# A change to a kernel

A Trainium2 kernel in Tile for eight cores. Each change is traced through the code before it is run; then its result is given, and at the end why.

## The inputs

From the reference program:

~~~python
kernel_name = 'mk_adaln_d1_jaxref_r4_969ac7'
_drawn_inputs = setup_float32
def setup_float32(seed: int=0):
    np.random.seed(seed)
    _w = jnp.asarray
    def _L0_attn_setup():
        import jax, jax.numpy as jnp
        import numpy as np
        HIDDEN = 512
        NUM_HEADS = 16
        HEAD_DIM = HIDDEN // NUM_HEADS
        RANK = 64
        BATCH = 1
        SEQ = 512
        key = jax.random.key(0)
        k1, k2, k3, k4, k5 = jax.random.split(key, 5)
        s_in = 0.02
        return {'hidden_states': jax.random.normal(k1, (BATCH, SEQ, HIDDEN), jnp.float32), 'Wq': jax.random.normal(k2, (RANK, HIDDEN), jnp.float32) * s_in, 'Wk': jax.random.normal(k3, (RANK, HIDDEN), jnp.float32) * s_in, 'Wv': jax.random.normal(k4, (HIDDEN, HIDDEN), jnp.float32) * s_in, 'Wo': jax.random.normal(k5, (HIDDEN, HIDDEN), jnp.float32) * s_in}
    _L0_attn_in = _L0_attn_setup()
    def _L0_ffn_setup():
        import math
        import jax, jax.numpy as jnp
        import numpy as np
        DIM = 512
        RANK = 8
        B, T = (4, 1024)
        def _orthogonal(key, n):
            a = jax.random.normal(key, (n, n), dtype=jnp.float32)
            q, r = jnp.linalg.qr(a)
            q = q * jnp.sign(jnp.diagonal(r))[None, :]
            return q
        key = jax.random.key(0)
        kx, kf = jax.random.split(key)
        x = jax.random.normal(kx, (B, T, DIM), dtype=jnp.float32)
        fkeys = jax.random.split(kf, RANK)
        factors = jnp.stack([_orthogonal(fkeys[r], DIM) * (r + 1) ** (-0.5) for r in range(RANK)])
        bias = jnp.zeros((DIM,), dtype=jnp.float32)
        return {'x': x, 'factors': factors, 'bias': bias}
    _L0_ffn_in = _L0_ffn_setup()
    _L0_c = _w((lambda *s: np.random.randn(*s).astype(np.float32) * 0.05)(4, 512))
    _L0_wmod = _w((lambda *s: np.random.randn(*s).astype(np.float32) * 0.05)(512, 6 * 512) * 512 ** (-0.5))
    _d = {'L0_attn_hidden_states': _L0_attn_in['hidden_states'], 'L0_attn_Wq': _L0_attn_in['Wq'], 'L0_attn_Wk': _L0_attn_in['Wk'], 'L0_attn_Wv': _L0_attn_in['Wv'], 'L0_attn_Wo': _L0_attn_in['Wo'], 'L0_ffn_factors': _L0_ffn_in['factors'], 'L0_ffn_bias': _L0_ffn_in['bias'], 'L0_c': _L0_c, 'L0_wmod': _L0_wmod}
    _x0 = _d['L0_attn_hidden_states']
    _d['L0_attn_hidden_states'] = jax.random.normal(jax.random.fold_in(jax.random.key(0), 1), (4, 1024, 512), dtype=_x0.dtype)
    del _x0
    return _d
def setup_float32(seed=0):
    import zlib
    import numpy as np
    out = dict(_drawn_inputs(seed))
    spreads = {'L0_ffn_bias': (0.0, 0.877)}
    factors = {'L0_attn_Wq': 7.96, 'L0_attn_Wk': 7.449, 'L0_attn_Wv': 7.243, 'L0_attn_Wo': 7.234}
    for name, (base, spread) in spreads.items():
        noise = np.random.default_rng([zlib.crc32(name.encode()), seed]).standard_normal(out[name].shape)
        drawn = base * np.exp(spread * noise) if base else spread * noise
        out[name] = jnp.asarray(drawn.astype(out[name].dtype))
    for name, factor in factors.items():
        out[name] = (out[name] * factor).astype(out[name].dtype)
    return out
def setup_inputs():
    return {k: jnp.asarray(v).astype(jnp.bfloat16) for k, v in setup_float32(0).items()}
~~~

## The kernel

This version passes the check below.

~~~python
from concourse import bass, mybir
from concourse.libnrt import (
    PhysicalAddress,
    get_dma_mask_from_physical,
    logical_to_physical_core_id,
)
from concourse.kernels.custom_comms.operand import DstId, remote_transfer
from concourse.masks import make_identity
F32 = mybir.dt.float32
BF16 = mybir.dt.bfloat16
F16 = mybir.dt.float16
ALU = mybir.AluOpType
ACTF = mybir.ActivationFunctionType
ET = mybir.EngineType
AX = mybir.AxisListType
P = 128
D = 512
EPS = 1e-5
MAX_SCALE = 64.0
def input_shard_spec():
    cores = ("core_a", "core_b", "hbm")
    return {
        "L0_attn_hidden_states": (("core_a", "core_b"), "hbm", None),
        "L0_attn_Wo": (("core_b", "hbm"), None),
        "L0_ffn_factors": (None, ("core_b", "hbm"), None),
        "L0_wmod": (None, cores),
    }
class Route:
    def __init__(self, arm):
        self.arm = arm
        self.rank = arm.logical % 8
        self.first = arm.logical - self.rank
    def phys(self, rank):
        return logical_to_physical_core_id(self.first + rank, self.arm.node_id_4)
    def mask(self, rank):
        return get_dma_mask_from_physical(self.arm.pa.phys, self.phys(rank))
    def mask_between(self, src, dst):
        return get_dma_mask_from_physical(self.phys(src), self.phys(dst))
    def dst(self, rank):
        pa = PhysicalAddress.from_phys(self.phys(rank))
        return DstId(rid=pa.rid, pnc=pa.pnc)
    def die_masks(self):
        first = self.rank - self.rank % 4
        taken, res = 0, {}
        for k in sorted(
            range(first, first + 4), key=lambda k: (bin(self.mask(k)).count("1"), k)
        ):
            free = self.mask(k) & ~taken
            mine = [e for e in range(16) if free >> e & 1][:4]
            assert len(mine) == 4
            res[k] = sum(1 << e for e in mine)
            taken |= res[k]
        return res
def arms(tc, engines):
    for arm in tc.SwitchCoreId(engines, n=256):
        yield Route(arm)
def kernel(tc, ins, outs):
    nc = tc.nc
    with (
        tc.sbuf_pool(name="const", bufs=1) as cp,
        tc.sbuf_pool(name="work", bufs=2) as wp,
        tc.psum_pool(name="ps", bufs=1) as pp,
        tc.manual_schedule(
            engines={ET.PE, ET.Activation, ET.DVE, ET.Pool, ET.SP}
        ),
    ):
        build(tc, nc, ins, outs[0], cp, wp, pp)
def build(tc, nc, ins, out, cp, wp, pp):
    def ps(tag, shape, dt, name):
        return pp.tile(shape, dt, name=name, tag=tag)
    def sb(shape, dt, name):
        return cp.tile(shape, dt, name=name)
    c_sb = sb([4, D], BF16, "c_sb")
    x_sb = sb([P, 4, D], BF16, "x_sb")
    wm_sb = sb([P, 4, 384], BF16, "wm_sb")
    wqk_sb = sb([P, D], BF16, "wqk_sb")
    wo_sb = sb([P, D], BF16, "wo_sb")
    wv_sb = sb([P, 4, D], BF16, "wv_sb")
    f_sb = sb([P, 8, D], BF16, "f_sb")
    bias_sb = sb([P, D], BF16, "bias_sb")
    x_in = ins["L0_attn_hidden_states"]
    nc.scalar.dma_start(out=c_sb[:], in_=ins["L0_c"][:, :])
    nc.sync.dma_start(out=x_sb[:, 0, :], in_=x_in[0, 0:P, :])
    nc.sync.dma_start(
        out=wm_sb[:], in_=ins["L0_wmod"][:, :].rearrange("(t p) c -> p t c", p=P)
    )
    for t in range(1, 4):
        nc.sync.dma_start(out=x_sb[:, t, :], in_=x_in[0, t * P : (t + 1) * P, :])
    nc.sync.dma_start(out=wqk_sb[0:64, :], in_=ins["L0_attn_Wq"][:, :])
    nc.sync.dma_start(out=wqk_sb[64:128, :], in_=ins["L0_attn_Wk"][:, :])
    nc.sync.dma_start(out=wo_sb[:], in_=ins["L0_attn_Wo"][:, :])
    nc.sync.dma_start(
        out=wv_sb[:], in_=ins["L0_attn_Wv"][:, :].rearrange("(t p) d -> p t d", p=P)
    )
    id_b = sb([P, P], BF16, "id_b")
    id_h = sb([P, P], F16, "id_h")
    ones_row = sb([1, P], F16, "ones_row")
    ones_col = sb([P, 1], BF16, "ones_col")
    ones_sq = sb([P, P], BF16, "ones_sq")
    mhalf = sb([P, 4], F32, "mhalf")
    wake = sb([1, 1], F32, "wake")
    make_identity(nc, id_b[:])
    nc.vector.memset(wake[:], 0.0)
    nc.vector.memset(ones_row[:], 1.0)
    nc.vector.memset(ones_col[:], 1.0)
    nc.vector.memset(mhalf[:], -0.5)
    nc.vector.memset(ones_sq[:], 1.0)
    nc.scalar.activation(wake[:], wake[:], ACTF.Exp)
    nc.vector.tensor_copy(id_h[:], id_b[:])
    zeros = sb([P, D], BF16, "zeros")
    nc.vector.memset(zeros[:], 0.0)
    def spin(n):
        for _ in range(n):
            nc.tensor.matmul(idle_ps[:], lhsT=id_b[:], rhs=zeros[:], start=True, stop=True)
    def load_factors():
        nc.vector.memset(f_sb[0:1, :, 0:1], 0.0)
        for g in range(0, 8, 2):
            nc.sync.dma_start(
                out=f_sb[:, g : g + 2, :],
                in_=ins["L0_ffn_factors"][g : g + 2, :, :].rearrange("r d e -> d r e"),
            )
        nc.sync.dma_start(
            out=bias_sb[:], in_=ins["L0_ffn_bias"][:].unsqueeze(0).to_broadcast([P, D])
        )
    mrow = sb([1, 3072], F16, "mrow")
    grow = sb([1, 3072], BF16, "grow")
    wvo = sb([P, 4, 4, P], BF16, "wvo")
    fsum = sb([P, 4, D], BF16, "fsum")
    ka = [sb([65, D], F16, f"ka{h}") for h in range(2)]
    vp = [sb([P, 4, D], BF16, f"vp{h}") for h in range(2)]
    recv = sb([P, 8, 4, D], BF16, "recv")
    qa = sb([65, D], F16, "qa")
    for h in range(2):
        nc.vector.memset(ka[h][64:65, :], MAX_SCALE)
    idle_ps = ps("x", [P, D], F32, "idle_ps")
    shared = [mrow, grow, wvo, fsum, ka[1], vp[1], recv]
    with tc.collective(
        replica_groups=[list(range(8))], shared_outs=[s[:] for s in shared], sems=16
    ) as cc:
        s_mod, s_g, s_wvo, s_f, s_k = cc.sems[0:5]
        s_v = cc.sems[5:9]
        s_o = cc.sems[9:12]
        s_e = cc.sems[12:16]
        spin(4)
        ct_ps = ps("r", [P, 4, 4], BF16, "ct_ps")
        for t in range(4):
            nc.tensor.transpose(
                ct_ps[:, t, :], c_sb[:, t * P : (t + 1) * P], id_b[0:4, 0:4]
            )
        ce = sb([P, 4, 4], F32, "ce")
        sct = sb([P, 4, 4, 2], BF16, "sct")
        nc.scalar.activation(ce[:], ct_ps[:], ACTF.Exp, scale=-1.0)
        st = sb([P, 4, 6], F32, "st")
        ag = sb([P, 4, 2], F32, "ag")
        rstd = sb([P, 4], F32, "rstd")
        ve = sb([P, 4], F32, "ve")
        xn = sb([P, 4, D], F16, "xn")
        xt = sb([P, 4, D], F16, "xt")
        def stats(t):
            nc.vector.bn_stats(st[:, t, :], x_sb[:, t, :])
            nc.vector.bn_aggr(ag[:, t, :], st[:, t, :])
        def rsq(sl):
            nc.vector.tensor_scalar_add(ve[:, sl], ag[:, sl, 1], EPS)
            nc.gpsimd.tensor_tensor(
                out=rstd[:, sl], in0=ve[:, sl], in1=mhalf[:, sl], op=ALU.pow
            )
        def norm(t):
            nc.vector.tensor_scalar(
                out=xn[:, t, :], in0=x_sb[:, t, :], scalar1=ag[:, t, 0:1],
                scalar2=rstd[:, t : t + 1], op0=ALU.subtract, op1=ALU.mult,
            )
        def xpose(t, tag):
            tp = ps(tag, [P, 4, P], F16, f"tp{t}")
            for dt in range(4):
                nc.tensor.transpose(tp[:, dt, :], xn[:, t, dt * P : (dt + 1) * P], id_h[:])
            o = xt[:, :, t * P : (t + 1) * P]
            if t % 2:
                nc.vector.tensor_copy(o, tp[:])
            else:
                nc.scalar.copy(o, tp[:])
        stats(0)
        nc.vector.tensor_scalar_add(ce[:], ce[:], 1.0)
        nc.vector.reciprocal(ce[:], ce[:])
        for k in range(2):
            nc.vector.tensor_tensor(out=sct[:, :, :, k], in0=ct_ps[:], in1=ce[:], op=ALU.mult)
        spin(2)
        m_ps = ps("y", [8, 384], F32, "m_ps")
        for t in range(4):
            nc.tensor.matmul(
                m_ps[:], lhsT=sct[:, t, :, :].rearrange("p b k -> p (b k)"),
                rhs=wm_sb[:, t, :], start=t == 0, stop=t == 3,
            )
        spin(2)
        stats(1)
        rsq(slice(0, 2))
        mv = sb([8, 384], F16, "mv")
        mg = sb([8, 384], BF16, "mg")
        nc.scalar.copy(mv[:], m_ps[:])
        nc.scalar.copy(mg[:], m_ps[:])
        for src, dst, sem in ((mv, mrow, s_mod), (mg, grow, s_g)):
            inc = cc.remote_dma_broadcast_einops(
                dst[:], src[:], remote_sem=sem, rearrange="R S c -> S () (R c)"
            )
            cc.wait_inc(sem, inc, acquire=[dst[:]])
        stats(2)
        stats(3)
        load_factors()
        rsq(slice(2, 4))
        wqkt = sb([P, 4, P], BF16, "wqkt")
        wq_ps = ps("r", [P, 4, P], BF16, "wq_ps")
        for t in range(4):
            nc.tensor.transpose(wq_ps[:, t, :], wqk_sb[:, t * P : (t + 1) * P], id_b[:])
        nc.scalar.copy(wqkt[:], wq_ps[:])
        wot = sb([P, 4, P], BF16, "wot")
        wot_ps = ps("s", [P, 4, P], BF16, "wot_ps")
        for ft in range(4):
            nc.tensor.transpose(wot_ps[:, ft, :], wo_sb[:, ft * P : (ft + 1) * P], id_b[:])
        nc.scalar.copy(wot[:], wot_ps[:])
        norm(0)
        norm(1)
        wvo_ps = ps("y", [P, 4, P], F32, "wvo_ps")
        for dt in range(4):
            for ft in range(4):
                nc.tensor.matmul(
                    wvo_ps[:, dt, :], lhsT=wv_sb[:, ft, dt * P : (dt + 1) * P],
                    rhs=wot[:, ft, :], start=ft == 0, stop=ft == 3,
                )
        xpose(0, "t")
        norm(2)
        norm(3)
        one = ones_row[0:1, 0:1]
        mc_ps = ps("r", [P, 6, 4], F32, "mc_ps")
        for k, ch in enumerate((1, 4, 0, 3)):
            for t in range(4):
                o = ch * D + t * P
                nc.tensor.matmul(
                    mc_ps[:, k, t : t + 1], lhsT=mrow[0:1, o : o + P], rhs=one,
                    start=True, stop=True,
                )
        for k, ch in enumerate((2, 5)):
            for t in range(4):
                o = ch * D + t * P
                nc.tensor.matmul(
                    mc_ps[:, 4 + k, t : t + 1], lhsT=grow[0:1, o : o + P],
                    rhs=ones_col[0:1, :], start=True, stop=True,
                )
        xpose(1, "o")
        mcol = sb([P, 4, 4], F32, "mcol")
        msh = sb([P, 2, 4], F16, "msh")
        nc.vector.tensor_scalar_add(mcol[:, 0:2, :], mc_ps[:, 0:2, :], 1.0)
        nc.vector.tensor_copy(msh[:], mc_ps[:, 2:4, :])
        nc.vector.tensor_copy(mcol[:, 2:4, :], mc_ps[:, 2:4, :])
        gr = sb([P, 2, 4], F32, "gr")
        nc.vector.tensor_copy(gr[:], mc_ps[:, 4:6, :])
        wvo_my = sb([P, 4, P], BF16, "wvo_my")
        nc.scalar.copy(wvo_my[:], wvo_ps[:])
        def send(pairs):
            for rt in arms(tc, [ET.Pool]):
                for to, src, dst, sem in pairs:
                    if to == "die":
                        masks = rt.die_masks()
                    else:
                        masks = {rt.rank ^ 1: rt.mask(rt.rank ^ 1)}
                    cc.remote_dma_fused(
                        [
                            remote_transfer(
                                dst_ids=[rt.dst(k)], dma_engine_mask=masks[k],
                                remote_sem=sem.sem, src=src, dst=dst(rt),
                            )
                            for k in masks
                        ]
                    )
        send([("die", wvo_my[:], lambda rt: wvo[:, rt.rank % 4, :, :], s_wvo)])
        cc.wait_inc(s_wvo, 16, acquire=[wvo[:]])
        xpose(2, "x")
        xpose(3, "s")
        wqm = sb([P, 4, P], F16, "wqm")
        for t in range(4):
            if t % 2 == 0:
                nc.vector.tensor_scalar(
                    out=wqm[:, t, :], in0=wqkt[:, t, :], scalar1=mcol[:, 0, t : t + 1],
                    scalar2=None, op0=ALU.mult,
                )
            else:
                nc.scalar.mul(wqm[:, t, :], wqkt[:, t, :], mcol[:, 0, t : t + 1])
        qb_ps = ps("r", [P, 1], F32, "qb_ps")
        for t in range(4):
            nc.tensor.matmul(
                qb_ps[:], lhsT=wqkt[:, t, :], rhs=msh[:, 0, t : t + 1], start=t == 0, stop=t == 3
            )
        qb = sb([P, 1], F32, "qb")
        nc.vector.tensor_copy(qb[:], qb_ps[:])
        qk_ps = ps("y", [P, D], F32, "qk_ps")
        for dt in range(4):
            nc.tensor.matmul(
                qk_ps[:], lhsT=wqm[:, dt, :], rhs=xt[:, dt, :], start=dt == 0, stop=dt == 3
            )
        gs = sb([P, 2, 4], F32, "gs")
        gc = sb([P, 2, 4], F32, "gc")
        nc.vector.scalar_tensor_tensor(
            out=gc[:], in0=gr[:], scalar=-1.0, in1=gr[:], op0=ALU.mult, op1=ALU.max
        )
        nc.vector.tensor_scalar(
            out=gs[:], in0=gr[:], scalar1=0.0, scalar2=-0.5, op0=ALU.is_ge, op1=ALU.add
        )
        nc.vector.tensor_scalar(
            out=gc[:], in0=gc[:], scalar1=0.25, scalar2=2.0, op0=ALU.max, op1=ALU.mult
        )
        ht = sb([P, 4, D], F16, "ht")
        def mod(dt):
            nc.vector.tensor_scalar(
                out=ht[:, dt, :], in0=xt[:, dt, :], scalar1=mcol[:, 0, dt : dt + 1],
                scalar2=mcol[:, 2, dt : dt + 1], op0=ALU.mult, op1=ALU.add,
            )
        mod(0)
        nc.vector.tensor_tensor(out=gc[:], in0=gc[:], in1=gs[:], op=ALU.mult)
        g_bc = [sb([P, D], BF16, f"g_bc{k}") for k in range(2)]
        diag = [sb([P, 4, P], BF16, f"diag{k}") for k in range(2)]
        def diags(k, eng):
            for t in range(4):
                eng.tensor_scalar(
                    out=diag[k][:, t, :], in0=id_b[:], scalar1=gc[:, k, t : t + 1],
                    scalar2=None, op0=ALU.mult,
                )
        def spread(k):
            g_ps = ps("x", [P, 4, P], F32, f"g_ps{k}")
            nc.tensor.matmul(g_ps[:], lhsT=ones_sq[:], rhs=diag[k][:], start=True, stop=True)
            nc.scalar.copy(g_bc[k][:], g_ps[:].rearrange("p a b -> p (a b)"))
        nc.scalar.activation(
            ka[0][0:64, :], qk_ps[64:128, :], ACTF.Identity, bias=qb[64:128, :]
        )
        nc.vector.tensor_scalar(
            out=qa[0:64, :], in0=qk_ps[0:64, :], scalar1=qb[0:64, :], scalar2=None, op0=ALU.add
        )
        send([("peer", ka[0][0:64, :], lambda rt: ka[1][0:64, :], s_k)])
        cc.wait_inc(s_k, 16, acquire=[ka[1][0:64, :]])
        cbsb = sb([P, 4, P], F16, "cbsb")
        nc.gpsimd.tensor_scalar(
            out=cbsb[:, :, 0:64], in0=mcol[:, 1, :].unsqueeze(2).to_broadcast([P, 4, 64]),
            scalar1=1.0 / D, scalar2=None, op0=ALU.mult,
        )
        nc.gpsimd.tensor_copy(
            cbsb[:, :, 64:128], mcol[:, 3, :].unsqueeze(2).to_broadcast([P, 4, 64])
        )
        diags(0, nc.vector)
        for dt in range(1, 4):
            mod(dt)
        f_ps = ps("t", [P, D], F32, "f_ps")
        def factors(lo, hi):
            for g in range(lo, hi):
                nc.tensor.matmul(
                    f_ps[:], lhsT=id_b[:], rhs=f_sb[:, g, :], start=g == 0, stop=g == 7
                )
        def values(t):
            v_ps = ps("o" if t % 2 else "y", [P, 4, P], F32, f"v_ps{t}")
            for dt in range(4):
                nc.tensor.matmul(
                    v_ps[:], lhsT=ht[:, dt, t * P : (t + 1) * P], rhs=wvo[:, :, dt, :],
                    start=dt == 0, stop=dt == 3,
                )
            nc.vector.tensor_tensor(
                out=vp[0][:, t, :], in0=v_ps[:].rearrange("p a b -> p (a b)"), in1=g_bc[0][:],
                op=ALU.mult,
            )
        def send_values(ts):
            send(
                [
                    ("peer", vp[0][:, t, :], (lambda rt, t=t: vp[1][:, t, :]), s_v[t])
                    for t in ts
                ]
            )
            for t in ts:
                cc.wait_inc(s_v[t], 16, acquire=[vp[1][:, t, :]])
        nms, pts, o_t, r_t, x2s, x2bs, rs2s, h2s = {}, {}, {}, {}, {}, {}, {}, {}
        def scores(i):
            s_ps = ps("s", [P, 2, D], F32, f"s_ps{i}")
            for h in range(2):
                nc.tensor.matmul(
                    s_ps[:, h, :], lhsT=qa[0:64, i * P : (i + 1) * P], rhs=ka[h][0:64, :],
                    start=True, stop=True,
                )
            nm = wp.tile([P, 1], BF16, name="nm")
            nc.vector.tensor_reduce(out=nm[:], in_=s_ps[:], axis=AX.XY, op=ALU.max, negate=True)
            nms[i] = nm
        def shift(i):
            mt_ps = ps("x", [1, P], BF16, f"mt_ps{i}")
            nc.tensor.transpose(mt_ps[:], nms[i][:], id_b[:])
            nc.scalar.mul(qa[64:65, i * P : (i + 1) * P], mt_ps[:], 1.0 / MAX_SCALE)
        def probs(i):
            t_ps = ps("t", [P, 8, P], F32, f"t_ps{i}")
            for jt in range(8):
                nc.tensor.matmul(
                    t_ps[:, jt, :], lhsT=ka[jt // 4][:, (jt % 4) * P : (jt % 4 + 1) * P],
                    rhs=qa[:, i * P : (i + 1) * P], start=True, stop=True,
                )
            pt = wp.tile([P, 8, P], BF16, name="pt")
            nc.scalar.activation(pt[:], t_ps[:], ACTF.Exp)
            pts[i] = pt
        def attend(i, jts, cols=slice(0, D)):
            if i not in o_t:
                o_t[i] = ps("o", [P, D], F32, f"o_ps{i}")
                r_t[i] = ps("r", [P, 1], F32, f"r_ps{i}")
            for jt in jts:
                if cols.start == 0:
                    nc.tensor.matmul(
                        r_t[i][:], lhsT=pts[i][:, jt, :], rhs=ones_col[:],
                        start=jt == 0, stop=jt == 7,
                    )
                nc.tensor.matmul(
                    o_t[i][:, cols], lhsT=pts[i][:, jt, :], rhs=vp[jt // 4][:, jt % 4, cols],
                    start=jt == 0, stop=jt == 7,
                )
        rinvs = {}
        def resid(i, cols=slice(0, D)):
            if i not in x2s:
                rinvs[i] = wp.tile([P, 1], F32, name="rinv")
                nc.vector.reciprocal(rinvs[i][:], r_t[i][:])
                x2s[i] = wp.tile([P, D], F16, name="x2")
            nc.vector.scalar_tensor_tensor(
                out=x2s[i][:, cols], in0=o_t[i][:, cols], scalar=rinvs[i][:],
                in1=x_sb[:, i, cols], op0=ALU.mult, op1=ALU.add,
            )
        st2s = {}
        def stats2(i, parts=1):
            if i not in st2s:
                st2s[i] = wp.tile([P, 2, 6], F32, name="st2")
            ag2 = wp.tile([P, 2], F32, name="ag2")
            ve2 = wp.tile([P, 1], F32, name="ve2")
            rs2 = wp.tile([P, 1], F32, name="rs2")
            if parts == 1:
                nc.vector.bn_stats(st2s[i][:, 0, :], x2s[i][:])
            else:
                nc.vector.bn_stats(st2s[i][:, 1, :], x2s[i][:, 256:512])
            nc.vector.bn_aggr(ag2[:], st2s[i][:, 0:parts, :])
            nc.vector.tensor_scalar_add(ve2[:], ag2[:, 1:2], EPS)
            nc.gpsimd.tensor_tensor(out=rs2[:], in0=ve2[:], in1=mhalf[:, 0:1], op=ALU.pow)
            rs2s[i] = rs2
        def rest(i, cols=slice(0, D)):
            if i not in x2bs:
                x2bs[i] = wp.tile([P, D], F32, name="x2b")
            nc.gpsimd.tensor_tensor(
                out=x2bs[i][:, cols], in0=x2s[i][:, cols], in1=b1_bc[:, cols], op=ALU.add
            )
        def turn(i, dts=range(4), tag="x"):
            t2 = ps(tag, [P, 4, P], F16, f"t2_{i}_{dts[0]}")
            if i not in h2s:
                h2s[i] = wp.tile([P, 4, P], F16, name="h2")
            lo, hi = dts[0], dts[-1] + 1
            for dt in dts:
                nc.tensor.transpose(t2[:, dt, :], x2s[i][:, dt * P : (dt + 1) * P], id_h[:])
            nc.scalar.copy(h2s[i][:, lo:hi, :], t2[:, lo:hi, :])
        outr = out[:, :, :].rearrange("b (h t p) d -> (b h) t p d", h=2, t=4)
        def mix(i, y, dts, cols=slice(0, D)):
            for dt in dts:
                nc.tensor.matmul(
                    y[:, cols], lhsT=h2s[i][:, dt, :], rhs=fc[:, dt, cols],
                    start=dt == 0, stop=dt == 3,
                )
        def finish(i, y, cols=slice(0, D)):
            nc.vector.scalar_tensor_tensor(
                out=recv[:, 0, i, cols], in0=y[:, cols], scalar=rs2s[i][:],
                in1=x2bs[i][:, cols], op0=ALU.mult, op1=ALU.add,
            )
        def gather(i, cols, sems):
            for rt in arms(tc, [ET.Pool, ET.SP]):
                if rt.rank:
                    sem = sems[rt.rank // 4 % len(sems)]
                    cc.remote_dma_fused(
                        [
                            remote_transfer(
                                dst_ids=[rt.dst(0)], dma_engine_mask=rt.mask(0),
                                remote_sem=sem.sem, src=recv[:, 0, i, cols],
                                dst=recv[:, rt.rank, i, cols],
                            )
                        ]
                    )
                else:
                    step = 8 // len(sems)
                    for k, sem in enumerate(sems):
                        lo, hi = k * step, (k + 1) * step
                        n = sum(
                            bin(rt.mask_between(s, 0)).count("1")
                            for s in range(max(lo, 1), hi)
                        )
                        cc.wait_inc(sem, n, acquire=[recv[:, max(lo, 1) : hi, i, cols]])
                        nc.sync.dma_start(
                            out=outr[lo:hi, i, :, cols].rearrange("r p d -> p r d"),
                            in_=recv[:, lo:hi, i, cols],
                        )
        def ffn(i):
            y = ps("y", [P, D], F32, f"y_ps{i}")
            mix(i, y, range(4))
            finish(i, y)
            gather(i, slice(0, D), [s_o[i]])
        lo4, hi4 = range(4), range(4, 8)
        spread(0)
        factors(0, 4)
        values(0)
        scores(0)
        diags(1, nc.gpsimd)
        values(1)
        send_values([0])
        factors(4, 8)
        f_my = sb([P, D], BF16, "f_my")
        nc.scalar.mul(f_my[:], f_ps[:], 8.0 ** -0.5)
        send_values([1])
        shift(0)
        values(2)
        send([("die", f_my[:], lambda rt: fsum[:, rt.rank % 4, :], s_f)])
        cc.wait_inc(s_f, 16, acquire=[fsum[:]])
        probs(0)
        values(3)
        send_values([2, 3])
        scores(1)
        spread(1)
        attend(0, lo4)
        shift(1)
        fs = sb([P, 4, D], BF16, "fs")
        fc = sb([P, 4, D], BF16, "fc")
        cm = sb([P, D], BF16, "cm")
        bb = sb([P, D], F32, "bb")
        b1_bc = sb([P, D], F32, "b1_bc")
        cm_ps = ps("y", [P, D], F32, "cm_ps")
        for t in range(4):
            nc.tensor.matmul(
                cm_ps[:], lhsT=cbsb[:, t, :], rhs=fsum[:, t, :], start=t == 0, stop=t == 3
            )
        attend(0, hi4)
        for t in range(4):
            nc.scalar.mul(fs[:, t, :], fsum[:, t, :], mcol[:, 1, t : t + 1])
            if t == 1:
                nc.scalar.copy(cm[0:64, :], cm_ps[0:64, :])
                nc.scalar.copy(cm[64:128, :], cm_ps[0:64, :])
                nc.scalar.copy(bb[0:64, :], cm_ps[64:128, :])
                nc.scalar.copy(bb[64:128, :], cm_ps[64:128, :])
        resid(0)
        probs(1)
        scores(2)
        nc.gpsimd.tensor_tensor(out=bb[:], in0=bb[:], in1=bias_sb[:], op=ALU.add)
        nc.gpsimd.tensor_tensor(out=b1_bc[:], in0=bb[:], in1=g_bc[1][:], op=ALU.mult)
        nc.vector.tensor_tensor(
            out=fs[:], in0=fs[:], in1=cm[:].unsqueeze(1).to_broadcast([P, 4, D]),
            op=ALU.subtract,
        )
        nc.vector.tensor_tensor(
            out=fc[:], in0=fs[:], in1=g_bc[1][:].unsqueeze(1).to_broadcast([P, 4, D]),
            op=ALU.mult,
        )
        attend(1, lo4)
        turn(0)
        shift(2)
        stats2(0)
        rest(0)
        attend(1, hi4)
        probs(2)
        resid(1)
        scores(3)
        ffn(0)
        stats2(1)
        rest(1)
        attend(2, lo4)
        turn(1)
        shift(3)
        attend(2, hi4)
        resid(2)
        probs(3)
        ffn(1)
        stats2(2)
        rest(2)
        left, right = slice(0, 256), slice(256, D)
        attend(3, range(8), left)
        turn(2)
        resid(3, left)
        ffn(2)
        attend(3, range(8), right)
        rest(3, left)
        st2s[3] = wp.tile([P, 2, 6], F32, name="st2")
        nc.vector.bn_stats(st2s[3][:, 0, :], x2s[3][:, left])
        turn(3, range(0, 2))
        resid(3, right)
        stats2(3, 2)
        rest(3, right)
        y_l = ps("t", [P, 2, D], F32, "y_l")
        y_r = ps("s", [P, 2, D], F32, "y_r")
        turn(3, range(2, 4), "y")
        mix(3, y_l[:, 0, :], range(0, 2), left)
        mix(3, y_r[:, 0, :], range(0, 2), right)
        mix(3, y_l[:, 0, :], range(2, 4), left)
        mix(3, y_r[:, 0, :], range(2, 4), right)
        finish(3, y_l[:, 0, :], left)
        gather(3, left, s_e[0:2])
        finish(3, y_r[:, 0, :], right)
        gather(3, right, s_e[2:4])
~~~

## The check

Each version is built for the chip and then run in the instruction-level simulator with its race detector on. The run must end, and the outputs must be finite and agree with the reference within bounds. A version can fail by a data race, a semaphore race, a deadlock, NaN or inf, wrong values, a read of memory that it has not written, or a refusal by the build. The simulator fills memory that was never written with NaN and refuses most reads of bytes that still belong to an earlier tile. Tile gives a tile its slot at its first write; tiles of one tag take their slots in the order in which the code first writes them, while other ready work may be reordered; a deadlock over slots is found when the kernel is built.

## Change 1, to the kernel above

~~~diff
--- before.py
+++ after.py
@@ -89,9 +89,11 @@
     nc.sync.dma_start(out=wqk_sb[0:64, :], in_=ins["L0_attn_Wq"][:, :])
     nc.sync.dma_start(out=wqk_sb[64:128, :], in_=ins["L0_attn_Wk"][:, :])
     nc.sync.dma_start(out=wo_sb[:], in_=ins["L0_attn_Wo"][:, :])
-    nc.sync.dma_start(
-        out=wv_sb[:], in_=ins["L0_attn_Wv"][:, :].rearrange("(t p) d -> p t d", p=P)
-    )
+    for h in range(2):
+        nc.sync.dma_start(
+            out=wv_sb[:, :, h * 256 : (h + 1) * 256],
+            in_=ins["L0_attn_Wv"][:, h * 256 : (h + 1) * 256].rearrange("(t p) d -> p t d", p=P),
+        )
     id_b = sb([P, P], BF16, "id_b")
     id_h = sb([P, P], F16, "id_h")
     ones_row = sb([1, P], F16, "ones_row")
@@ -112,16 +114,13 @@
     def spin(n):
         for _ in range(n):
             nc.tensor.matmul(idle_ps[:], lhsT=id_b[:], rhs=zeros[:], start=True, stop=True)
-    def load_factors():
-        nc.vector.memset(f_sb[0:1, :, 0:1], 0.0)
-        for g in range(0, 8, 2):
+    def load_factors(lo, hi):
+        nc.vector.memset(f_sb[0:1, lo:hi, 0:1], 0.0)
+        for g in range(lo, hi, 2):
             nc.sync.dma_start(
                 out=f_sb[:, g : g + 2, :],
                 in_=ins["L0_ffn_factors"][g : g + 2, :, :].rearrange("r d e -> d r e"),
             )
-        nc.sync.dma_start(
-            out=bias_sb[:], in_=ins["L0_ffn_bias"][:].unsqueeze(0).to_broadcast([P, D])
-        )
     mrow = sb([1, 3072], F16, "mrow")
     grow = sb([1, 3072], BF16, "grow")
     wvo = sb([P, 4, 4, P], BF16, "wvo")
@@ -135,12 +134,11 @@
     idle_ps = ps("x", [P, D], F32, "idle_ps")
     shared = [mrow, grow, wvo, fsum, ka[1], vp[1], recv]
     with tc.collective(
-        replica_groups=[list(range(8))], shared_outs=[s[:] for s in shared], sems=16
+        replica_groups=[list(range(8))], shared_outs=[s[:] for s in shared], sems=19
     ) as cc:
         s_mod, s_g, s_wvo, s_f, s_k = cc.sems[0:5]
         s_v = cc.sems[5:9]
-        s_o = cc.sems[9:12]
-        s_e = cc.sems[12:16]
+        s_o = [cc.sems[9 + 2 * k : 11 + 2 * k] for k in range(5)]
         spin(4)
         ct_ps = ps("r", [P, 4, 4], BF16, "ct_ps")
         for t in range(4):
@@ -169,15 +167,15 @@
                 out=xn[:, t, :], in0=x_sb[:, t, :], scalar1=ag[:, t, 0:1],
                 scalar2=rstd[:, t : t + 1], op0=ALU.subtract, op1=ALU.mult,
             )
-        def xpose(t, tag):
+        def xpose(t, tag, eng):
             tp = ps(tag, [P, 4, P], F16, f"tp{t}")
             for dt in range(4):
                 nc.tensor.transpose(tp[:, dt, :], xn[:, t, dt * P : (dt + 1) * P], id_h[:])
             o = xt[:, :, t * P : (t + 1) * P]
-            if t % 2:
+            if eng is nc.scalar:
+                nc.scalar.copy(o, tp[:])
+            else:
                 nc.vector.tensor_copy(o, tp[:])
-            else:
-                nc.scalar.copy(o, tp[:])
         stats(0)
         nc.vector.tensor_scalar_add(ce[:], ce[:], 1.0)
         nc.vector.reciprocal(ce[:], ce[:])
@@ -203,55 +201,50 @@
             )
             cc.wait_inc(sem, inc, acquire=[dst[:]])
         stats(2)
+        load_factors(0, 4)
         stats(3)
-        load_factors()
         rsq(slice(2, 4))
+        wot = sb([P, 4, P], BF16, "wot")
+        wot_ps = ps("s", [P, 4, P], BF16, "wot_ps")
+        for ft in range(4):
+            nc.tensor.transpose(wot_ps[:, ft, :], wo_sb[:, ft * P : (ft + 1) * P], id_b[:])
+        nc.scalar.copy(wot[:], wot_ps[:])
         wqkt = sb([P, 4, P], BF16, "wqkt")
         wq_ps = ps("r", [P, 4, P], BF16, "wq_ps")
         for t in range(4):
             nc.tensor.transpose(wq_ps[:, t, :], wqk_sb[:, t * P : (t + 1) * P], id_b[:])
         nc.scalar.copy(wqkt[:], wq_ps[:])
-        wot = sb([P, 4, P], BF16, "wot")
-        wot_ps = ps("s", [P, 4, P], BF16, "wot_ps")
-        for ft in range(4):
-            nc.tensor.transpose(wot_ps[:, ft, :], wo_sb[:, ft * P : (ft + 1) * P], id_b[:])
-        nc.scalar.copy(wot[:], wot_ps[:])
         norm(0)
         norm(1)
         wvo_ps = ps("y", [P, 4, P], F32, "wvo_ps")
-        for dt in range(4):
-            for ft in range(4):
-                nc.tensor.matmul(
-                    wvo_ps[:, dt, :], lhsT=wv_sb[:, ft, dt * P : (dt + 1) * P],
-                    rhs=wot[:, ft, :], start=ft == 0, stop=ft == 3,
-                )
-        xpose(0, "t")
+        def fuse(dts):
+            for dt in dts:
+                for ft in range(4):
+                    nc.tensor.matmul(
+                        wvo_ps[:, dt, :], lhsT=wv_sb[:, ft, dt * P : (dt + 1) * P],
+                        rhs=wot[:, ft, :], start=ft == 0, stop=ft == 3,
+                    )
+        one = ones_row[0:1, 0:1]
+        mc_ps = ps("r", [P, 6, 4], F32, "mc_ps")
+        def columns(k, ch, row, unit):
+            for t in range(4):
+                o = ch * D + t * P
+                nc.tensor.matmul(
+                    mc_ps[:, k, t : t + 1], lhsT=row[0:1, o : o + P], rhs=unit,
+                    start=True, stop=True,
+                )
+        fuse((0, 1))
+        xpose(0, "t", nc.scalar)
+        fuse((2, 3))
         norm(2)
         norm(3)
-        one = ones_row[0:1, 0:1]
-        mc_ps = ps("r", [P, 6, 4], F32, "mc_ps")
-        for k, ch in enumerate((1, 4, 0, 3)):
-            for t in range(4):
-                o = ch * D + t * P
-                nc.tensor.matmul(
-                    mc_ps[:, k, t : t + 1], lhsT=mrow[0:1, o : o + P], rhs=one,
-                    start=True, stop=True,
-                )
-        for k, ch in enumerate((2, 5)):
-            for t in range(4):
-                o = ch * D + t * P
-                nc.tensor.matmul(
-                    mc_ps[:, 4 + k, t : t + 1], lhsT=grow[0:1, o : o + P],
-                    rhs=ones_col[0:1, :], start=True, stop=True,
-                )
-        xpose(1, "o")
+        columns(0, 1, mrow, one)
+        columns(1, 0, mrow, one)
         mcol = sb([P, 4, 4], F32, "mcol")
-        msh = sb([P, 2, 4], F16, "msh")
-        nc.vector.tensor_scalar_add(mcol[:, 0:2, :], mc_ps[:, 0:2, :], 1.0)
-        nc.vector.tensor_copy(msh[:], mc_ps[:, 2:4, :])
-        nc.vector.tensor_copy(mcol[:, 2:4, :], mc_ps[:, 2:4, :])
-        gr = sb([P, 2, 4], F32, "gr")
-        nc.vector.tensor_copy(gr[:], mc_ps[:, 4:6, :])
+        msh = sb([P, 4], F16, "msh")
+        nc.vector.tensor_scalar_add(mcol[:, 0, :], mc_ps[:, 0, :], 1.0)
+        nc.vector.tensor_copy(msh[:], mc_ps[:, 1, :])
+        nc.vector.tensor_copy(mcol[:, 1, :], mc_ps[:, 1, :])
         wvo_my = sb([P, 4, P], BF16, "wvo_my")
         nc.scalar.copy(wvo_my[:], wvo_ps[:])
         def send(pairs):
@@ -272,48 +265,61 @@
                     )
         send([("die", wvo_my[:], lambda rt: wvo[:, rt.rank % 4, :, :], s_wvo)])
         cc.wait_inc(s_wvo, 16, acquire=[wvo[:]])
-        xpose(2, "x")
-        xpose(3, "s")
+        xpose(1, "o", nc.scalar)
         wqm = sb([P, 4, P], F16, "wqm")
         for t in range(4):
-            if t % 2 == 0:
-                nc.vector.tensor_scalar(
-                    out=wqm[:, t, :], in0=wqkt[:, t, :], scalar1=mcol[:, 0, t : t + 1],
-                    scalar2=None, op0=ALU.mult,
-                )
-            else:
-                nc.scalar.mul(wqm[:, t, :], wqkt[:, t, :], mcol[:, 0, t : t + 1])
-        qb_ps = ps("r", [P, 1], F32, "qb_ps")
+            nc.vector.tensor_scalar(
+                out=wqm[:, t, :], in0=wqkt[:, t, :], scalar1=mcol[:, 0, t : t + 1],
+                scalar2=None, op0=ALU.mult,
+            )
+        xpose(2, "x", nc.vector)
+        xpose(3, "s", nc.scalar)
+        columns(2, 4, mrow, one)
+        columns(3, 3, mrow, one)
+        columns(4, 2, grow, ones_col[0:1, :])
+        columns(5, 5, grow, ones_col[0:1, :])
+        gr = sb([P, 2, 4], F32, "gr")
+        gs = sb([P, 2, 4], F32, "gs")
+        gc = sb([P, 2, 4], F32, "gc")
+        nc.vector.tensor_copy(gr[:], mc_ps[:, 4:6, :])
+        nc.vector.tensor_scalar_add(mcol[:, 2, :], mc_ps[:, 2, :], 1.0)
+        nc.vector.tensor_copy(mcol[:, 3, :], mc_ps[:, 3, :])
+        qb_ps = ps("s", [P, 1], F32, "qb_ps")
         for t in range(4):
             nc.tensor.matmul(
-                qb_ps[:], lhsT=wqkt[:, t, :], rhs=msh[:, 0, t : t + 1], start=t == 0, stop=t == 3
+                qb_ps[:], lhsT=wqkt[:, t, :], rhs=msh[:, t : t + 1], start=t == 0, stop=t == 3
             )
         qb = sb([P, 1], F32, "qb")
         nc.vector.tensor_copy(qb[:], qb_ps[:])
-        qk_ps = ps("y", [P, D], F32, "qk_ps")
-        for dt in range(4):
-            nc.tensor.matmul(
-                qk_ps[:], lhsT=wqm[:, dt, :], rhs=xt[:, dt, :], start=dt == 0, stop=dt == 3
-            )
-        gs = sb([P, 2, 4], F32, "gs")
-        gc = sb([P, 2, 4], F32, "gc")
-        nc.vector.scalar_tensor_tensor(
-            out=gc[:], in0=gr[:], scalar=-1.0, in1=gr[:], op0=ALU.mult, op1=ALU.max
-        )
-        nc.vector.tensor_scalar(
-            out=gs[:], in0=gr[:], scalar1=0.0, scalar2=-0.5, op0=ALU.is_ge, op1=ALU.add
-        )
-        nc.vector.tensor_scalar(
-            out=gc[:], in0=gc[:], scalar1=0.25, scalar2=2.0, op0=ALU.max, op1=ALU.mult
-        )
+        qk_ps = [ps(tag, [P, 256], F32, f"qk_ps{tag}") for tag in ("y", "o")]
+        for h in range(2):
+            for dt in range(4):
+                nc.tensor.matmul(
+                    qk_ps[h][:], lhsT=wqm[:, dt, :], rhs=xt[:, dt, h * 256 : (h + 1) * 256],
+                    start=dt == 0, stop=dt == 3,
+                )
         ht = sb([P, 4, D], F16, "ht")
         def mod(dt):
             nc.vector.tensor_scalar(
                 out=ht[:, dt, :], in0=xt[:, dt, :], scalar1=mcol[:, 0, dt : dt + 1],
-                scalar2=mcol[:, 2, dt : dt + 1], op0=ALU.mult, op1=ALU.add,
-            )
+                scalar2=mcol[:, 1, dt : dt + 1], op0=ALU.mult, op1=ALU.add,
+            )
+        nc.scalar.activation(
+            ht[:, 3, :], xt[:, 3, :], ACTF.Identity, bias=mcol[:, 1, 3:4], scale=mcol[:, 0, 3:4]
+        )
+        nc.vector.scalar_tensor_tensor(
+            out=gc[:], in0=gr[:], scalar=-1.0, in1=gr[:], op0=ALU.mult, op1=ALU.max
+        )
+        nc.vector.tensor_scalar(
+            out=gs[:], in0=gr[:], scalar1=0.0, scalar2=-0.5, op0=ALU.is_ge, op1=ALU.add
+        )
         mod(0)
+        nc.vector.tensor_scalar(
+            out=gc[:], in0=gc[:], scalar1=0.25, scalar2=2.0, op0=ALU.max, op1=ALU.mult
+        )
+        mod(1)
         nc.vector.tensor_tensor(out=gc[:], in0=gc[:], in1=gs[:], op=ALU.mult)
+        mod(2)
         g_bc = [sb([P, D], BF16, f"g_bc{k}") for k in range(2)]
         diag = [sb([P, 4, P], BF16, f"diag{k}") for k in range(2)]
         def diags(k, eng):
@@ -326,25 +332,32 @@
             g_ps = ps("x", [P, 4, P], F32, f"g_ps{k}")
             nc.tensor.matmul(g_ps[:], lhsT=ones_sq[:], rhs=diag[k][:], start=True, stop=True)
             nc.scalar.copy(g_bc[k][:], g_ps[:].rearrange("p a b -> p (a b)"))
-        nc.scalar.activation(
-            ka[0][0:64, :], qk_ps[64:128, :], ACTF.Identity, bias=qb[64:128, :]
-        )
-        nc.vector.tensor_scalar(
-            out=qa[0:64, :], in0=qk_ps[0:64, :], scalar1=qb[0:64, :], scalar2=None, op0=ALU.add
-        )
+        def evac_act(dst, lo, h):
+            nc.scalar.activation(
+                dst[0:64, h * 256 : (h + 1) * 256], qk_ps[h][lo : lo + 64, :], ACTF.Identity,
+                bias=qb[lo : lo + 64, :],
+            )
+        def evac_dve(dst, lo, h):
+            nc.vector.tensor_scalar(
+                out=dst[0:64, h * 256 : (h + 1) * 256], in0=qk_ps[h][lo : lo + 64, :],
+                scalar1=qb[lo : lo + 64, :], scalar2=None, op0=ALU.add,
+            )
+        evac_act(ka[0], 64, 0)
+        evac_dve(ka[0], 64, 1)
+        evac_dve(qa, 0, 0)
+        evac_act(qa, 0, 1)
         send([("peer", ka[0][0:64, :], lambda rt: ka[1][0:64, :], s_k)])
         cc.wait_inc(s_k, 16, acquire=[ka[1][0:64, :]])
+        load_factors(4, 8)
+        nc.sync.dma_start(
+            out=bias_sb[:], in_=ins["L0_ffn_bias"][:].unsqueeze(0).to_broadcast([P, D])
+        )
         cbsb = sb([P, 4, P], F16, "cbsb")
         nc.gpsimd.tensor_scalar(
-            out=cbsb[:, :, 0:64], in0=mcol[:, 1, :].unsqueeze(2).to_broadcast([P, 4, 64]),
+            out=cbsb[:, :, 0:64], in0=mcol[:, 2, :].unsqueeze(2).to_broadcast([P, 4, 64]),
             scalar1=1.0 / D, scalar2=None, op0=ALU.mult,
         )
-        nc.gpsimd.tensor_copy(
-            cbsb[:, :, 64:128], mcol[:, 3, :].unsqueeze(2).to_broadcast([P, 4, 64])
-        )
         diags(0, nc.vector)
-        for dt in range(1, 4):
-            mod(dt)
         f_ps = ps("t", [P, D], F32, "f_ps")
         def factors(lo, hi):
             for g in range(lo, hi):
@@ -371,6 +384,7 @@
             )
             for t in ts:
                 cc.wait_inc(s_v[t], 16, acquire=[vp[1][:, t, :]])
+        small = ps("r", [P, 2 * P], F32, "small")
         nms, pts, o_t, r_t, x2s, x2bs, rs2s, h2s = {}, {}, {}, {}, {}, {}, {}, {}
         def scores(i):
             s_ps = ps("s", [P, 2, D], F32, f"s_ps{i}")
@@ -383,9 +397,8 @@
             nc.vector.tensor_reduce(out=nm[:], in_=s_ps[:], axis=AX.XY, op=ALU.max, negate=True)
             nms[i] = nm
         def shift(i):
-            mt_ps = ps("x", [1, P], BF16, f"mt_ps{i}")
-            nc.tensor.transpose(mt_ps[:], nms[i][:], id_b[:])
-            nc.scalar.mul(qa[64:65, i * P : (i + 1) * P], mt_ps[:], 1.0 / MAX_SCALE)
+            nc.tensor.matmul(small[0:1, P:], lhsT=nms[i][:], rhs=id_b[:], start=True, stop=True)
+            nc.scalar.mul(qa[64:65, i * P : (i + 1) * P], small[0:1, P:], 1.0 / MAX_SCALE)
         def probs(i):
             t_ps = ps("t", [P, 8, P], F32, f"t_ps{i}")
             for jt in range(8):
@@ -399,11 +412,11 @@
         def attend(i, jts, cols=slice(0, D)):
             if i not in o_t:
                 o_t[i] = ps("o", [P, D], F32, f"o_ps{i}")
-                r_t[i] = ps("r", [P, 1], F32, f"r_ps{i}")
+                r_t[i] = small[:, i : i + 1]
             for jt in jts:
                 if cols.start == 0:
                     nc.tensor.matmul(
-                        r_t[i][:], lhsT=pts[i][:, jt, :], rhs=ones_col[:],
+                        r_t[i], lhsT=pts[i][:, jt, :], rhs=ones_col[:],
                         start=jt == 0, stop=jt == 7,
                     )
                 nc.tensor.matmul(
@@ -414,8 +427,8 @@
         def resid(i, cols=slice(0, D)):
             if i not in x2s:
                 rinvs[i] = wp.tile([P, 1], F32, name="rinv")
-                nc.vector.reciprocal(rinvs[i][:], r_t[i][:])
-                x2s[i] = wp.tile([P, D], F16, name="x2")
+                nc.vector.reciprocal(rinvs[i][:], r_t[i])
+                x2s[i] = wp.tile([P, D], F16, name="x2", bufs=3)
             nc.vector.scalar_tensor_tensor(
                 out=x2s[i][:, cols], in0=o_t[i][:, cols], scalar=rinvs[i][:],
                 in1=x_sb[:, i, cols], op0=ALU.mult, op1=ALU.add,
@@ -437,7 +450,7 @@
             rs2s[i] = rs2
         def rest(i, cols=slice(0, D)):
             if i not in x2bs:
-                x2bs[i] = wp.tile([P, D], F32, name="x2b")
+                x2bs[i] = wp.tile([P, D], F32, name="x2b", bufs=3)
             nc.gpsimd.tensor_tensor(
                 out=x2bs[i][:, cols], in0=x2s[i][:, cols], in1=b1_bc[:, cols], op=ALU.add
             )
@@ -462,25 +475,24 @@
                 in1=x2bs[i][:, cols], op0=ALU.mult, op1=ALU.add,
             )
         def gather(i, cols, sems):
-            for rt in arms(tc, [ET.Pool, ET.SP]):
+            for rt in arms(tc, [ET.Pool]):
                 if rt.rank:
-                    sem = sems[rt.rank // 4 % len(sems)]
                     cc.remote_dma_fused(
                         [
                             remote_transfer(
                                 dst_ids=[rt.dst(0)], dma_engine_mask=rt.mask(0),
-                                remote_sem=sem.sem, src=recv[:, 0, i, cols],
+                                remote_sem=sems[rt.rank // 4].sem, src=recv[:, 0, i, cols],
                                 dst=recv[:, rt.rank, i, cols],
                             )
                         ]
                     )
-                else:
-                    step = 8 // len(sems)
-                    for k, sem in enumerate(sems):
-                        lo, hi = k * step, (k + 1) * step
+        def store(pieces):
+            for rt in arms(tc, [ET.Pool, ET.SP]):
+                if rt.rank == 0:
+                    for i, cols, far, sem in pieces:
+                        lo, hi = far * 4, far * 4 + 4
                         n = sum(
-                            bin(rt.mask_between(s, 0)).count("1")
-                            for s in range(max(lo, 1), hi)
+                            bin(rt.mask_between(s, 0)).count("1") for s in range(max(lo, 1), hi)
                         )
                         cc.wait_inc(sem, n, acquire=[recv[:, max(lo, 1) : hi, i, cols]])
                         nc.sync.dma_start(
@@ -491,29 +503,34 @@
             y = ps("y", [P, D], F32, f"y_ps{i}")
             mix(i, y, range(4))
             finish(i, y)
-            gather(i, slice(0, D), [s_o[i]])
+            gather(i, full, s_o[i])
+        full, left, right = slice(0, D), slice(0, 256), slice(256, D)
         lo4, hi4 = range(4), range(4, 8)
-        spread(0)
         factors(0, 4)
         values(0)
+        spread(0)
         scores(0)
-        diags(1, nc.gpsimd)
         values(1)
         send_values([0])
+        values(2)
+        send_values([1])
+        shift(0)
         factors(4, 8)
         f_my = sb([P, D], BF16, "f_my")
         nc.scalar.mul(f_my[:], f_ps[:], 8.0 ** -0.5)
-        send_values([1])
-        shift(0)
-        values(2)
         send([("die", f_my[:], lambda rt: fsum[:, rt.rank % 4, :], s_f)])
         cc.wait_inc(s_f, 16, acquire=[fsum[:]])
         probs(0)
         values(3)
         send_values([2, 3])
+        nc.gpsimd.tensor_copy(
+            cbsb[:, :, 64:128], mcol[:, 3, :].unsqueeze(2).to_broadcast([P, 4, 64])
+        )
+        diags(1, nc.gpsimd)
         scores(1)
-        spread(1)
         attend(0, lo4)
+        attend(0, hi4)
+        resid(0)
         shift(1)
         fs = sb([P, 4, D], BF16, "fs")
         fc = sb([P, 4, D], BF16, "fc")
@@ -525,17 +542,15 @@
             nc.tensor.matmul(
                 cm_ps[:], lhsT=cbsb[:, t, :], rhs=fsum[:, t, :], start=t == 0, stop=t == 3
             )
-        attend(0, hi4)
         for t in range(4):
-            nc.scalar.mul(fs[:, t, :], fsum[:, t, :], mcol[:, 1, t : t + 1])
-            if t == 1:
-                nc.scalar.copy(cm[0:64, :], cm_ps[0:64, :])
-                nc.scalar.copy(cm[64:128, :], cm_ps[0:64, :])
-                nc.scalar.copy(bb[0:64, :], cm_ps[64:128, :])
-                nc.scalar.copy(bb[64:128, :], cm_ps[64:128, :])
-        resid(0)
+            nc.scalar.mul(fs[:, t, :], fsum[:, t, :], mcol[:, 2, t : t + 1])
         probs(1)
         scores(2)
+        nc.scalar.copy(cm[0:64, :], cm_ps[0:64, :])
+        nc.scalar.copy(cm[64:128, :], cm_ps[0:64, :])
+        nc.scalar.copy(bb[0:64, :], cm_ps[64:128, :])
+        nc.scalar.copy(bb[64:128, :], cm_ps[64:128, :])
+        spread(1)
         nc.gpsimd.tensor_tensor(out=bb[:], in0=bb[:], in1=bias_sb[:], op=ALU.add)
         nc.gpsimd.tensor_tensor(out=b1_bc[:], in0=bb[:], in1=g_bc[1][:], op=ALU.mult)
         nc.vector.tensor_tensor(
@@ -565,29 +580,30 @@
         resid(2)
         probs(3)
         ffn(1)
+        store([(0, full, 0, s_o[0][0]), (0, full, 1, s_o[0][1])])
         stats2(2)
         rest(2)
-        left, right = slice(0, 256), slice(256, D)
-        attend(3, range(8), left)
+        attend(3, lo4)
         turn(2)
-        resid(3, left)
+        attend(3, range(4, 6))
         ffn(2)
-        attend(3, range(8), right)
-        rest(3, left)
-        st2s[3] = wp.tile([P, 2, 6], F32, name="st2")
-        nc.vector.bn_stats(st2s[3][:, 0, :], x2s[3][:, left])
-        turn(3, range(0, 2))
-        resid(3, right)
-        stats2(3, 2)
-        rest(3, right)
+        store([(1, full, 0, s_o[1][0]), (1, full, 1, s_o[1][1])])
+        attend(3, range(6, 8))
+        resid(3)
+        rest(3)
+        stats2(3)
+        turn(3)
         y_l = ps("t", [P, 2, D], F32, "y_l")
         y_r = ps("s", [P, 2, D], F32, "y_r")
-        turn(3, range(2, 4), "y")
-        mix(3, y_l[:, 0, :], range(0, 2), left)
-        mix(3, y_r[:, 0, :], range(0, 2), right)
-        mix(3, y_l[:, 0, :], range(2, 4), left)
-        mix(3, y_r[:, 0, :], range(2, 4), right)
+        mix(3, y_l[:, 0, :], range(4), left)
+        mix(3, y_r[:, 0, :], range(4), right)
         finish(3, y_l[:, 0, :], left)
-        gather(3, left, s_e[0:2])
+        gather(3, left, s_o[3])
         finish(3, y_r[:, 0, :], right)
-        gather(3, right, s_e[2:4])
+        gather(3, right, s_o[4])
+        store(
+            [
+                (2, full, 0, s_o[2][0]), (3, left, 0, s_o[3][0]), (3, right, 0, s_o[4][0]),
+                (2, full, 1, s_o[2][1]), (3, left, 1, s_o[3][1]), (3, right, 1, s_o[4][1]),
+            ]
+        )
~~~

### Trace

1. Hunks in order.
- `wv_sb` load is split into two column halves, 0:256 and 256:512.
- `load_factors(lo, hi)` takes a range; the bias load moves later.
- Semaphores go from 16 to 19; `s_o` becomes five pairs over 9..18; `s_e` goes.
- `xpose` takes an engine. The `wot`/`wqkt` transposes swap order, and `wvo_ps` matmuls become `fuse`.
- `mc_ps` (tag "r") is filled by `columns` in two batches with new k indices. `msh` becomes [P, 4], and the `mcol` rows are renumbered.
- `qb_ps` moves to tag "s". `qk_ps` becomes two [P, 256] tiles, tags "y" and "o".
- `ht[:, 3, :]` is made by an activation.
- `small`, [P, 256] F32, tag "r", replaces `mt_ps` and all `r_ps` tiles. `shift` becomes a matmul.
- `x2` and `x2b` get three slots.
- `gather` only sends; `store` waits and stores.
- The tail order changes: `attend(0, hi4)` moves earlier, `spread(1)` later, and block 3's `attend`, `resid` and `rest` are no longer split by columns.

2. Loads. The column halves 0:256 and 256:512 cover all of `wv_sb`. `load_factors(0, 4)` and `load_factors(4, 8)` cover g = 0, 2, 4, 6. The second call and the bias load precede `factors(4, 8)` and the `bb` add, so every byte has a writer ahead of its reader.

3. Renumbered rows. `columns(0, 1, ...)` gives scale 1 and `columns(1, 0, ...)` shift 0; `mcol` row 0 is scale + 1 and row 1 is shift. `mod` reads rows 0 and 1. `columns(2, 4)` feeds row 2 (scale + 1), read by `cbsb[:, :, 0:64]` and `fs`. `columns(3, 3)` feeds row 3, read by `cbsb[:, :, 64:128]`. Gates are k = 4, 5, as `gr` reads them. The names and rows agree.

4. Do the second-batch `columns` spoil values in `mc_ps`? Each matmul is `start=True, stop=True`, so none adds to an earlier result. A start clears written bits, not data. Closed.

5. Tags. "r": `ct_ps`, `wq_ps`, `mc_ps`, `small`. "s": `wot_ps`, `tp3`, `qb_ps`, then scores. "y": `m_ps`, `wvo_ps`, `qk_ps[0]`, then `v_ps0`. "o": `tp1`, `qk_ps[1]`, then `v_ps1`. Each earlier tile's last reader is written ahead of the next tile's first write; for example, all four `evac_*` calls precede `values(0)`. Banks: x, y, r, o take one each, s and t two each, eight in all. No slot cycle shows.

6. Semaphores. `9 + 2 * k : 11 + 2 * k` for k = 0 is 9:11 and for k = 4 is 17:19, inside 19. `sems[rt.rank // 4]` sends ranks 1..3 to element 0 and 4..7 to element 1. `store` with far = 0 sums masks of ranks 1..3, and far = 1 those of 4..7. Each semaphore serves one piece once. The own slice `recv[:, 0, i, cols]` is written by `finish` before the store is issued in the code. Counts match their senders.

7. New operands. `shift`: lhsT [P, 1] BF16, rhs [P, 128] BF16, output `small[0:1, 128:256]` F32, 512 bytes. That is legal, and ScalarE reads PSUM. The activation for `ht[:, 3, :]` takes [P, 1] bias and scale. Fine.

8. `small` holds 256 × 4 = 1024 bytes per partition, so it lies in one bank. Columns 0..3 hold the running sums `r_t[i]`; columns 128..255 hold the shift row. Question: does a shift matmul fall inside an open sum? By the Trainium skill's PSUM page, a start matmul clears the written bits of the whole 2 KiB bank over the 32-partition quadrants that it writes. A later matmul without start overwrites where the bit is clear.

9. Block 0: `attend(0, lo4)`, `attend(0, hi4)`, `resid(0)`, `shift(1)`. The sum is complete and read before the shift. Closed for i = 0.

10. Block 1: that part of the sequence is unchanged: `attend(1, lo4)`, `turn(0)`, `shift(2)`, `stats2(0)`, `rest(0)`, `attend(1, hi4)`. PE is among the manually scheduled engines, so its matmuls keep this order, and matmuls complete in program order. After lo4, `small[:, 1]` holds the sum of jt 0..3 with bits set. `shift(2)` writes `small[0:1, P:]` with `start=True`; its output lies in quadrant 0, so bits of partitions 0..31 are cleared, column 1 included. Then jt = 4 runs with `start=jt == 0` false: partitions 0..31 overwrite, and the others add. Final `r` in rows 0..31 is the sum of jt 4..7 only.

11. Block 2 is the same: `attend(2, lo4)`, `turn(1)`, `shift(3)`, `attend(2, hi4)`. Block 3 has no shift inside. `o_t[i]` is in the bank of tag "o" and keeps its full sum. Before the change the shift went to tag "x", another bank.

12. Is the result finite? The size of `r` decides. Scores are `ka` by `qa` over 64 rows with no scale. Entries of Wq have deviation 0.02 × 7.96 = 0.159, so a q entry is about 0.159 × √512 = 3.6; k likewise is about 3.4. A score has deviation near 8 × 3.6 × 3.4 ≈ 97. The shift subtracts the maximum over all 1024 keys, so one key holds nearly all the weight. About half of the rows have that key in jt 0..3, which `r` has lost. The best key of the other half typically lies tens below, so `r` is about exp(-30), and exp below about -90 leaves zero.

13. `reciprocal` then gives about 1e13, or inf for zero. `resid` multiplies the full `o_t`, of order one, by it into `x2`, which is F16 with a largest finite value of 65504. A gap of about 11 already overflows, and most affected rows pass it. `x2` gets inf, and `bn_stats` forms a mean and variance from inf. NaN follows on the path to the output.

14. Remaining tail: `attend(3, ...)` covers jt 0..3, 4..5, 6..7 once each. `stats2(3)` uses part 0 only, which it writes. Nothing further opens.

15. Ranking: on a chip, by the PSUM page's rule, steps 10 to 13 hold on every schedule, since PE order is fixed, and no race is needed. The shared bank is reached through one tile with ordered accesses, so an error of order is not expected first. The forecast is inf or NaN arising from the lost half of the softmax denominator; finite wrong values are the alternative if no affected row overflowed, which is unlikely with such peaked scores.

Verdict before the run: it produces NaN or inf (chance of passing: 4 in 100).

### Result

The version read memory that it had not written, or went out of bounds.

~~~text
concourse.bass_interp.WorkerFailure: Worker process crashed during simulation: 1 (exit code 1), 2 (exit code 1), 3 (exit code 1), 4 (exit code 1), 5 (exit code 1), 6 (exit code 1), 7 (exit code 1), 8 (exit code 1)
Worker 1 raised RuntimeError: Attempt to read data for sbuf tensor g_bc0_600 (id: 53) accessed memory that's uninitialized
(The other workers' errors are in this exception's `raised`, and on stderr.)
~~~

## Trying a fix

Worker 1 reports a read of the never-written sbuf tensor `g_bc0_600`, id 53. `values(0)` multiplies `v_ps0` by `g_bc[0][:]`; the only writer of that tile is the `nc.scalar.copy` in `spread(0)`. The change moved `spread(0)` after `values(0)`, so the first read precedes its writer. A semaphore cannot supply a missing earlier write. `diags(0, nc.vector)` already precedes both calls, so the swap supplies it. `g_bc[1]` has no such slip: `spread(1)` precedes its readers. The same reordering question matters in the bank of `small`: steps 10 and 11 hold, and their fault stands behind this one. `shift(2)` and `shift(3)` must leave the open sums; placing each after its `hi4` call keeps the shared bank.

~~~diff
--- before.py
+++ after.py
@@ -508,6 +508,6 @@
         lo4, hi4 = range(4), range(4, 8)
         factors(0, 4)
+        spread(0)
         values(0)
-        spread(0)
         scores(0)
         values(1)
@@ -564,8 +564,8 @@
         attend(1, lo4)
         turn(0)
-        shift(2)
         stats2(0)
         rest(0)
         attend(1, hi4)
+        shift(2)
         probs(2)
         resid(1)
@@ -576,6 +576,6 @@
         attend(2, lo4)
         turn(1)
+        attend(2, hi4)
         shift(3)
-        attend(2, hi4)
         resid(2)
         probs(3)
~~~

`g_bc[0]` is written before `values(0)`. Each shift now follows jt = 7 and still precedes the matching `probs`; clearing bits then leaves the finished sum readable. Tile orders the DVE and ScalarE reads of `small` against PE writes. No tile or semaphore count is added, and tag "x" keeps a consistent order. The remaining risk is a hidden fault in the new `store` arms or in the reordered tail, which no run has reached yet. Chance of passing: 85 in 100.

The patched version passed the check.

The run confirms that with all three moves the version passes; it was not run on a chip. The patch cures both faults. It gives up the placement of block 0's projection matmuls ahead of the spread, and the early place of `shift(2)` and `shift(3)`, which now come after the second half of each sum. A bank away from `small`, such as tag "x" that held `mt_ps`, would also have served the shift. No run tested the two shift moves alone.

## Why change 1 failed

In this kernel, a tile's bytes count as written only by accesses that the code traces earlier. Tile therefore had no producer for the read in `values(0)` to wait on, and could only make the later copy wait for that read. `g_bc[0]` has its own slot in the `const` pool, and nothing wrote it before. In the first kernel `spread(0)` stood before `factors(0, 4)` and `values(0)`, which protected the read. This follows from the code's order and the message.

For `small`, the rule is the one in step 8: no start matmul may fall in a bank and quadrant where a sum is still open. A separate bank, tag "x", protected the sums before the change.

On a chip, by the code, `vp[0][:, 0, :]` would be whatever SBUF held times the projection, and it would be sent to the peer.

The trace in hindsight. The forecast was wrong about the first failure: the run stopped on an unwritten `g_bc0`, which the trace never examined. Step 1 recorded `spread(1)` moving but not `spread(0)` moving behind `values(0)`.

Step 15, "The forecast is inf or NaN arising from the lost half of the softmax denominator", is false as the first failure: the simulator refuses the earlier read before any softmax sum is formed.

The second fault, in steps 8, 10 and 11, agrees with the Trainium skill's PSUM page, but no run showed it alone. The patched version does not have it: `shift(2)` and `shift(3)` follow the complete sums, while `small` keeps its bank.

To carry over. When a change reorders calls to helper functions, list each buffer a helper reads through an outer name, such as `g_bc[0]` in `values`, and find its writer among the calls that now come earlier.
